# A change to a kernel

A Trainium2 kernel in raw Bass. Each change is traced through the code before it is run; then its result is given, and at the end why.

## The inputs

From the reference program:

~~~python
kernel_name = 'mk_adaln_ffn_d1_seqx_r4_cbbf86'
_drawn_inputs = setup_inputs
def setup_inputs(seed: int=0):
    np.random.seed(seed)
    _w = jnp.asarray
    def _rec_inputs():
        import jax
        import jax.numpy as jnp
        _rk = jax.random.key(seed)
        x = -7.109e-05 + 0.9999 * jax.random.normal(jax.random.fold_in(_rk, 1), (64, 64, 1024), jnp.float32)
        _lenS = 64 - jax.random.randint(jax.random.fold_in(_rk, 7), (64,), 0, max(1, 64 // 4) + 1, jnp.int32)
        _lenS2 = 64 - jax.random.randint(jax.random.fold_in(_rk, 8), (64,), 0, max(1, 64 // 4) + 1, jnp.int32)
        itok_B_0_15 = jax.random.randint(jax.random.fold_in(_rk, 11), (64,), 0, 16, jnp.int32)
        return (x, itok_B_0_15)
    x, itok_B_0_15 = _rec_inputs()
    def _L0_cond_setup():
        import jax, jax.numpy as jnp
        import numpy as np
        B, C, T = (64, 64, 1024)
        S, D = (16, 64)
        key = jax.random.key(seed)
        k1, k2, k3 = jax.random.split(key, 3)
        x = jax.random.normal(k1, (B, C, T), dtype=jnp.float32)
        condition = jax.random.randint(k2, (B,), 0, S, dtype=jnp.int64)
        bound = float(np.sqrt(6.0 / C))
        weights = jax.random.uniform(k3, (S, C, D), dtype=jnp.float32, minval=-bound, maxval=bound)
        return {'x': x, 'condition': condition, 'weights': weights}
    _L0_cond_all = _L0_cond_setup()
    _L0_cond_in = {k: v for k, v in _L0_cond_all.items() if k in ('weights',)}
    del _L0_cond_all
    def _L0_ffn_setup():
        import jax, jax.numpy as jnp
        import numpy as np
        NUM_EXPERTS = 4
        HIDDEN = 1024
        RANK = 8
        ALPHA = 8.0
        SCALE = ALPHA / RANK
        key = jax.random.key(seed)
        ks = jax.random.split(key, 6)
        B, T, H, E, R = (4, 1024, HIDDEN, NUM_EXPERTS, RANK)
        x = jax.random.normal(ks[0], (B, T, H), dtype=jnp.float32)
        W_up = jax.random.normal(ks[1], (H, H), dtype=jnp.float32) / np.sqrt(H)
        gate_w = jax.random.normal(ks[2], (E, H), dtype=jnp.float32) / np.sqrt(H)
        expert_bias = jnp.zeros((E,), dtype=jnp.float32)
        lora_A = jax.random.normal(ks[3], (E, R, H), dtype=jnp.float32) / np.sqrt(H)
        lora_B = jax.random.normal(ks[4], (E, H, R), dtype=jnp.float32) * 0.01
        return {'x': x, 'W_up': W_up, 'gate_w': gate_w, 'expert_bias': expert_bias, 'lora_A': lora_A, 'lora_B': lora_B}
    _L0_ffn_all = _L0_ffn_setup()
    _L0_ffn_in = {k: v for k, v in _L0_ffn_all.items() if k in ('W_up', 'gate_w', 'expert_bias', 'lora_A', 'lora_B')}
    del _L0_ffn_all
    return {'x': x, 'itok_B_0_15': itok_B_0_15, 'L0_cond_weights': _L0_cond_in['weights'], 'L0_ffn_W_up': _L0_ffn_in['W_up'], 'L0_ffn_gate_w': _L0_ffn_in['gate_w'], 'L0_ffn_expert_bias': _L0_ffn_in['expert_bias'], 'L0_ffn_lora_A': _L0_ffn_in['lora_A'], 'L0_ffn_lora_B': _L0_ffn_in['lora_B']}
def setup_inputs(seed=0):
    import zlib
    import numpy as np
    out = dict(_drawn_inputs(seed))
    spreads = {'L0_ffn_expert_bias': (0.0, 0.1)}
    factors = {}
    for name, (base, spread) in spreads.items():
        noise = np.random.default_rng([zlib.crc32(name.encode()), seed]).standard_normal(out[name].shape)
        drawn = base * np.exp(spread * noise) if base else spread * noise
        out[name] = jnp.asarray(drawn.astype(out[name].dtype))
    for name, factor in factors.items():
        out[name] = (out[name] * factor).astype(out[name].dtype)
    return out
~~~

## The kernel

This version passes the check below. Parts that the changes do not touch are left out, as marked.

~~~python
import concourse.bass as bass
from concourse import mybir
from contextlib import ExitStack
def adaln_ffn_kernel(
    nc: bass.Bass,
    x: bass.AP,
    cond_index: bass.AP,
    cond_weights: bass.AP,
    w_up: bass.AP,
    gate_w: bass.AP,
    expert_bias: bass.AP,
    lora_a: bass.AP,
    lora_b: bass.AP,
    out: bass.AP,
):
# ... lines 16 to 21 left out
    B, C, T = x.shape
    S, _, D = cond_weights.shape
    O, _ = w_up.shape
    E, R, _ = lora_a.shape
    P = 128
    KC = T // P
    OC = O // P
    KH = KC // 2
    OH = OC // 2
    HALF = T // 2
    ER = E * R
    GC = E + ER
    BANK = 512
    QUARTER = BANK // 2
    STRIP = 32
# ... lines 37 to 44 left out
    WIDE = BANK + GC
    ctx = ExitStack()
    with ctx:
        def sb(name, shape, dt):
            return ctx.enter_context(nc.sbuf_tensor(name, shape, dt))
        def banks(name, n):
            return ctx.enter_context(nc.psum_tensor(name, [P, n, BANK], fp32))
        def sem(name):
            return ctx.enter_context(nc.semaphore(name))
        w_of, hl = {}, {}
        index_sb = sb("index_sb", [1, B], i32)
        sb("gap_i", [P, ER], fp32)
        raw = ExitStack()
        w_raw = raw.enter_context(nc.sbuf_tensor("w_raw", [P, OH, T], fp32))
        raw.close()
        for op in ("s1", "s4", "s3", "a22", "a11", "a12", "s2"):
            hl[op] = sb("hl_" + op, [P, 2, KH, P], fp32r)
        z_parts = sb("z_parts", [P, 4, ER], fp32)
        z_t = [sb(f"z_t{t}", [P, P], fp32r) for t in range(2)]
        ident = sb("ident", [P, P], fp32)
        zeros = sb("zeros", [P, P], fp32)
        cond_pair = sb("cond_pair", [P, 4, P], fp32)
        x_sb = sb("x_sb", [P, 4, T], fp32)
        lora_b_hl = sb("lora_b_hl", [P, O], fp32r)
        def weight(op):
            return sb("w_" + op, [P, 2, KH, WIDE if op in ROUTED else BANK], fp32r)
        for op in ("s1", "s4", "a22", "a11"):
            w_of[op] = weight(op)
        rank_w = sb("rank_w", [P, E], fp32)
        best = sb("best", [P, 1], fp32)
        ranks = sb("ranks", [P, E], fp32)
        first = sb("first", [P, 1], fp32)
        w_of["a12"] = weight("a12")
        for op in ("s2", "s3"):
            sb("gap_" + op, [P, 32], fp32)
            w_of[op] = weight(op)
        early = ExitStack()
        t_sb = early.enter_context(nc.sbuf_tensor("t_sb", [P, OH, BANK], fp32))
        b12_sb = early.enter_context(nc.sbuf_tensor("b12_sb", [P, OH, BANK], fp32))
        lora_b4 = early.enter_context(nc.sbuf_tensor("lora_b4", [P, OC, 4, ER], fp32))
        lora_b_sb = early.enter_context(nc.sbuf_tensor("lora_b_sb", [P, E, OC, R], fp32))
        router_sb = early.enter_context(nc.sbuf_tensor("router_sb", [GC, T], fp32))
        early.close()
        sb("gap_q", [P, 32], fp32)
        w_q = {n: sb(f"w_q{n}", [P, 2, 2, QUARTER], fp32r) for n in (5, 6, 7)}
        middle = ExitStack()
        rebuilt_b22 = middle.enter_context(nc.sbuf_tensor("rebuilt_b22", [P, 2, 2, 2, QUARTER], fp32))
        middle.close()
        hl_q = {n: sb(f"hl_q{n}", [P, 2, 2, P], fp32r) for n in (5, 6, 3, 7)}
        a22_even = sb("a22_even", [P, BANK], fp32)
        q_sum = {n: sb(f"q_sum{n}", [P, QUARTER], fp32) for n in (5, 6)}
        sb("gap_end", [P, 224], fp32)
        a11 = sb("a11", [P, BANK], fp32)
        a12 = sb("a12", [P, BANK], fp32)
        a21 = sb("a21", [P, BANK], fp32)
        a22 = sb("a22", [P, BANK], fp32)
        s1_sum = sb("s1_sum", [P, BANK], fp32)
        s2_sum = sb("s2_sum", [P, BANK], fp32)
# ... lines 103 to 108 stand in the diff
        bank_c = banks("bank_c", 1)
        y_ps = banks("y_ps", 2)
# ... lines 111 to 116 stand in the diff
        pair_zero = sem("pair_zero")
        pair_loaded = [sem(f"pair_loaded{s}") for s in range(4)]
        index_loaded = sem("index_loaded")
        router_loaded = sem("router_loaded")
        bias_loaded = sem("bias_loaded")
        lora_b_loaded = sem("lora_b_loaded")
        lora_b_copied = sem("lora_b_copied")
        w_up_loaded = [sem(f"w_up_loaded{c}") for c in range(OC)]
        x_loaded = [sem(f"x_loaded{s}") for s in range(4)]
        stored = [sem(f"stored{t}") for t in range(2)]
        piece_stage = {b: [sem(f"{b}_{c}_stage") for c in range(OH)] for b in ("b11", "b21", "b12", "b22")}
        t_stage = {k: [sem(f"t{k}_{c}_stage") for c in range(OH)] for k in (1, 2, 3, 4)}
        gate_stage = sem("gate_stage")
        gate_diff_high = sem("gate_diff_high")
        gate_diff_low = sem("gate_diff_low")
        lora_stage = [sem(f"lora{h}_stage") for h in range(2)]
        y_done = sem("y_done")
        y_summed = sem("y_summed")
        s1_added = sem("s1_added")
        s2_added = sem("s2_added")
        s3_added = sem("s3_added")
        s4_added = sem("s4_added")
        high = {op: sem("high_" + op) for op in OPS}
        low = {op: sem("low_" + op) for op in OPS}
        product_done = {op: sem("product_" + op) for op in OPS}
# ... lines 142 to 191 left out
        TURNED, HIGH, LOW = 1, 2, 3
        FORMED = 1
        WEIGHT_OF = {"b11": "a11", "b21": "a12", "b22": "s4", 1: "s1", 2: "s2", 3: "s3", 4: "a22"}
        BANK_OF = {("b21", 0): (bank_b, 0), ("b11", 0): (bank_y, 0), ("b12", 0): (y_ps, 1),
                   ("b22", 0): (bank_x, 0), "gate": (bank_y, 1), ("b11", 1): (y_ps, 1),
                   ("b21", 1): (bank_x, 1), ("b12", 1): (bank_y, 1), ("b22", 1): (bank_x, 0),
                   ("b11", 2): (bank_y, 1), ("b12", 2): (y_ps, 0), ("b22", 2): (bank_c, 0),
                   ("b11", 3): (y_ps, 0), ("b12", 3): (y_ps, 1), ("b22", 3): (y_ps, 1), "lora0": (bank_c, 0),
                   "lora1": (bank_b, 0), ("b21", 2): (y_ps, 1), ("b21", 3): (y_ps, 0)}
        LAST_TURNED = ("b21", 3)
# ... lines 202 to 204 left out
        def bank_of(name):
            bank, n = BANK_OF[name]
            return bank[:, n, :]
# ... lines 208 to 212 left out
        def t_place(k, c):
            return {1: t_sb[:, c, :], 2: b12_sb[:, c, :], 3: bank_of(("b11", c)), 4: bank_of(("b21", c))}[k]
        def strips(ap, j):
            return ap.rearrange("q (c j n) -> q j c n", j=4, n=STRIP)[:, j, :, :]
        def raw_slot(row):
            return row // OH * 2 + row % 2
        def low_sum(eng, k, c):
            eng.wait_ge(t_stage[k][c], HIGH)
            eng.tensor_tensor(turn_target(WEIGHT_OF[k], c, 1), by_k(t_place(k, c)),
                              turn_target(WEIGHT_OF[k], c, 0).bitcast(fp32), ALU.subtract).then_inc(t_stage[k][c], 1)
# ... lines 223 to 242 left out
        def lora_columns(ap, h):
            return ap.rearrange("q (p j) -> q j p", j=OC)[:, h * OH:(h + 1) * OH, :]
# ... lines 245 to 248 left out
            eng.wait_ge(s1_added, q + 1)
            eng.tensor_tensor(s2_sum[:, :], s1_sum[:, :], a11[:, :], ALU.subtract).then_inc(s2_added, 1)
        def add_s3(eng, q):
            eng.wait_ge(s1_added, q + 1)
            eng.tensor_tensor(a21[:, :], a11[:, :], a21[:, :], ALU.subtract).then_inc(s3_added, 1)
        def add_s4(eng, q):
            eng.wait_ge(s2_added, q + 1)
            eng.wait_ge(low["a12"], q + 1)
            eng.tensor_tensor(a12[:, :], a12[:, :], s2_sum[:, :], ALU.subtract).then_inc(s4_added, 1)
        @block.sync
        def _(sp):
            def load_pair(q, par, t):
                for b in range(2):
                    rows = slice(b * C, (b + 1) * C)
                    index = sp.value_load(index_sb[0:1, bass.ds(4 * q + 2 * t + b, 1)], min_val=0, max_val=S - 1)
                    sp.dma_start(cond_pair[rows, 2 * par + t, b * D:(b + 1) * D],
                                 cond_weights[bass.ds(index, 1), :, :].rearrange("s c d -> (s c) d"))\
                       .then_inc(pair_loaded[2 * par + t], 16)
            def load_first_pair(q, t):
                sp.wait_ge(index_loaded, 16)
                sp.wait_ge(pair_zero, 1)
                load_pair(q, q, t)
            def load_next_pair(q, par, t):
                sp.wait_ge(y_done, 4 * q + 2 * t - 6)
                load_pair(q, par, t)
# ... lines 274 to 280 stand in the diff
            load_w_up(4)
            load_w_up(1)
            sp.dma_start(x_sb[:, 0, :], x_pairs[0]).then_inc(x_loaded[0], 16)
            load_first_pair(0, 0)
            load_w_up(5)
            load_w_up(2)
            load_w_up(6)
            load_first_pair(0, 1)
            sp.dma_start(x_sb[:, 1, :], x_pairs[1]).then_inc(x_loaded[1], 16)
            load_w_up(3)
            load_w_up(7)
            sp.dma_start(lora_b_sb[:, :, :, :], lora_b.rearrange("e (p j) r -> p e j r", p=P)).then_inc(lora_b_loaded, 16)
            load_first_pair(1, 0)
            sp.dma_start(x_sb[:, 2, :], x_pairs[2]).then_inc(x_loaded[2], 16)
            sp.wait_ge(bias_zero, 1)
            sp.dma_start(bias_sb[:, 0:E], expert_bias.rearrange("(a n) -> a n", a=1).to_broadcast([P, E]))\
              .then_inc(bias_loaded, 16)
            load_first_pair(1, 1)
            sp.dma_start(x_sb[:, 3, :], x_pairs[3]).then_inc(x_loaded[3], 16)
            def store(q, par, t, half):
                sp.dma_start(out_pairs[2 * q + t, :, half * BANK:(half + 1) * BANK], x_part(par, t, half))\
                    .then_inc(stored[t], 16)
            def store_quarter(q, par, n):
                cols = slice(BANK + n * QUARTER, BANK + (n + 1) * QUARTER)
                sp.dma_start(out_pairs[2 * q, :, cols], x_sb[:, 2 * par, cols]).then_inc(stored[0], 16)
# ... lines 306 to 334 left out
                    sp.wait_ge(c12_out, q + 1)
                    store_quarter(q, 1, 1)
                else:
                    load_next_pair(q + 2, 1, 0)
                    load_next_pair(q + 2, 1, 1)
                    store_even_rest(q, g)
                    sp.wait_ge(stored[1], 32 * q)
                    sp.dma_start(x_sb[:, 1, :], x_pairs[2 * q + 3]).then_inc(x_loaded[1], 16)
                    store_first_tile(q, 1)
                    store_second_tile(q, 1)
            store_first_tile(0, 0)
            store_second_tile(0, 0)
            load_next_pair(2, 0, 0)
            load_next_pair(2, 0, 1)
            load_next_pair(3, 1, 0)
            load_next_pair(3, 1, 1)
            store_first_tile(1, 1)
            store_second_tile(1, 1)
            in_pairs(sp, even, odd)
            sp.wait_ge(stored[0], 32 * BLOCKS + 16)
            sp.wait_ge(stored[1], 32 * BLOCKS)
        @block.gpsimd
        def _(pool):
            pool.memset(ident[:, :], 0.0).then_inc(ident_zero, 1)
# ... lines 359 to 364 stand in the diff
                pool.memset(rank_w[:, e:e + 1], float(E - e)).then_inc(const_done, 1)
            def spread_lora():
                pool.wait_ge(lora_b_copied, 1)
                pool.tensor_copy(lora_b4[:, :, 1, :], lora_b4[:, :, 0, :])
                pool.tensor_tensor(lora_b4[:, :, 2, :].rearrange("p j (e r) -> p j e r", e=E),
                                   lora_b_sb[:, :, :, :].rearrange("p e j r -> p j e r"),
                                   lora_b4[:, :, 0, :].rearrange("p j (e r) -> p j e r", e=E), ALU.subtract)\
                    .then_inc(lora_b_copied, 1)
                pool.wait_ge(lora_b_copied, 2)
                pool.tensor_copy(lora_b4[:, :, 3, :], lora_b4[:, :, 2, :]).then_inc(lora_b_copied, 1)
            low_sum(pool, 2, 0)
            low_operand(pool, "a12", a12, 0)
            low_operand(pool, "a11", a11, 0)
            low_sum(pool, 2, 1)
            add_s1(pool, 0)
            spread_lora()
            add_s2(pool, 0)
            add_s3(pool, 0)
            low_operand(pool, "s2", s2_sum, 0)
            low_sum(pool, 2, 3)
            add_s4(pool, 0)
            low_operand(pool, "s3", a21, 0)
            low_operand(pool, "s1", s1_sum, 0)
            low_operand(pool, "a22", a22, 0)
# ... lines 389 to 402 left out
            def one(q):
                pool.wait_ge(low["s1"], q)
                for c in range(OH):
                    pool.wait_ge(t_stage[1][c], LOW)
# ... lines 407 to 440 left out
        def _(act):
# ... lines 442 to 447 left out
            def move_first_y(t, h, to):
                act.wait_ge(y_done, Y_AT[t, h])
                act.activation(to[:, :], first_y_bank(t, h), ACT.Copy).then_inc(y_summed, 1)
            def round_operand(op, src, q, used):
                if used:
                    act.wait_ge(product_done[op], q)
                act.activation(hl[op][:, 0, :, :], src[:, :].rearrange("q (k n) -> q k n", n=P), ACT.Copy)\
                   .then_inc(high[op], 1)
            def round_a11(q, used):
                act.wait_ge(y_summed, 4 * q + 1)
                round_operand("a11", a11, q, used)
            def round_a12(q, used):
                act.wait_ge(y_summed, 4 * q + 2)
                round_operand("a12", a12, q, used)
            def round_a22(q, used):
                act.wait_ge(y_summed, 4 * q + 4)
                round_operand("a22", a22, q, used)
            def round_s1(q, used):
                act.wait_ge(s1_added, q + 1)
                round_operand("s1", s1_sum, q, used)
            def round_s2(q, used):
                act.wait_ge(s2_added, q + 1)
                round_operand("s2", s2_sum, q, used)
            def round_s4(q, used):
                act.wait_ge(s4_added, q + 1)
                round_operand("s4", a12, q, used)
            def round_s3(q, used):
                act.wait_ge(s3_added, q + 1)
                round_operand("s3", a21, q, used)
            def round_piece(b, c):
# ... lines 478 to 486 stand in the diff
            def round_gate():
                halves = bank_of("gate")[:, 0:KC * GC].rearrange("q (h k c) -> q h k c", h=2, c=GC)
                act.wait_ge(gate_stage, TURNED)
                act.activation(gate_diff[:, :, :], halves[:, 0], ACT.Copy)
                act.activation(gate_target("a11", 0), halves[:, 0], ACT.Copy)
                act.activation(gate_target("a12", 0), halves[:, 1], ACT.Copy)
                act.activation(gate_target("s2", 0), halves[:, 1], ACT.Copy).then_inc(gate_stage, 1)
            def round_lora():
                act.wait_ge(lora_b_loaded, 16)
                act.activation(lora_b4[:, :, 0, :].rearrange("p j (e r) -> p j e r", e=E).bitcast(fp32r),
                               lora_b_sb[:, :, :, :].rearrange("p e j r -> p j e r"), ACT.Copy).then_inc(lora_b_copied, 1)
            def copy_lora(h):
                act.wait_ge(lora_stage[h], TURNED)
                act.activation(lora_columns(lora_b_hl[:, :], h), bank_of(f"lora{h}").rearrange("q (j p) -> q j p", p=P),
                               ACT.Copy).then_inc(lora_stage[h], 1)
            def round_gate_difference():
                act.wait_ge(gate_stage, LOW)
                act.activation(gate_target("s3", 0), gate_diff[:, :, :], ACT.Copy).then_inc(gate_diff_high, 1)
            def move_first_z(src):
                act.wait_ge(z_turned, 1)
                act.activation(z_t[0][:, :], src, ACT.Copy).then_inc(z_ready, 1)
            def wait_all_turned():
                b, c = LAST_TURNED
                act.wait_ge(piece_stage[b][c], TURNED)
            def move_z(q, par, t, bank):
                act.wait_ge(z_turned, 2 * q + t + 1)
                if not (isinstance(q, int) and q == 0):
                    act.wait_ge(delta22 if t else delta12, q)
                act.activation(z_t[t][:, :], bank[:, 0:P], ACT.Copy).then_inc(z_ready, 1)
            act.wait_ge(ident_done, 1)
# ... lines 517 to 523 stand in the diff
            round_piece("b21", 1)
            round_sum(2, 0)
# ... lines 526 to 539 stand in the diff
            round_sum(3, 1)
            move_first_y(1, 1, a22)
            round_sum(4, 1)
# ... lines 543 to 549 stand in the diff
            copy_lora(0)
            round_s2(0, False)
            copy_lora(1)
            round_sum(3, 3)
            round_sum(2, 3)
            round_piece("b21", 2)
            act.wait_ge(low["a11"], 1)
            act.wait_ge(s2_added, 1)
            act.wait_ge(s3_added, 1)
            move_first_y(2, 0, a11)
            round_sum(1, 1)
            round_sum(3, 2)
            round_piece("b21", 3)
            wait_all_turned()
            round_s3(0, False)
            round_s1(0, False)
            round_s4(0, False)
            round_sum(1, 3)
            round_sum(4, 2)
            act.wait_ge(y_summed, Y_AT[1, 1])
            round_operand("a22", a22, 0, False)
            act.wait_ge(s1_added, 1)
            act.wait_ge(low["s3"], 1)
            move_first_y(3, 0, a21)
            round_sum(1, 0)
# ... lines 575 to 589 left out
            def round_even_a22(q, g):
# ... lines 591 to 595 left out
                act.activation(hl["a22"][:, 0, :, :], by_k(a22_even[:, :]), ACT.Copy).then_inc(high["a22"], 1)
            def round_odd_a22(q, g):
                act.wait_ge(quarter_done, quarters(g, 2))
                act.activation(hl["a22"][:, 0, 2:4, :], two(columns(a22, 1)), ACT.Copy).then_inc(odd_high, 1)
            def round_quarter(n, g):
                act.wait_ge(quarter_sum, sums(g, n))
                act.activation(hl_q[n][:, 0, :, :], two(QUARTER_SUM[n]), ACT.Copy).then_inc(quarter_high, 1)
            def round_fine(n):
                act.wait_ge(fine_sum, FINE_AT[n])
                act.activation(fine_weight(n, 0), FINE_SUM[n], ACT.Copy).then_inc(fine_high, 1)
# ... lines 606 to 658 left out
        def _(pe):
            def wait_y_inputs(q, par, t):
                pe.wait_ge(x_loaded[2 * par + t], 8 * (q - par) + 16)
                pe.wait_ge(pair_loaded[2 * par + t], 16 * (q - par) + 32)
                pe.wait_ge(y_summed, 4 * q + 2 * t)
            def make_y(q, par, t):
                for d in range(2):
                    for j in range(4):
                        for b in range(2):
                            rows = slice(b * C, (b + 1) * C)
                            at = b * D + d * STRIP
                            mm = pe.matmul(y_ps[j * STRIP:(j + 1) * STRIP, b, d * QUARTER:(d + 1) * QUARTER],
                                           cond_pair[rows, 2 * par + t, at:at + STRIP],
                                           strips(x_sb[rows, 2 * par + t, :], j),
                                           start=True, stop=True, tile_position=(b * C, j * STRIP))
                mm.then_inc(y_done, 2)
            def make_first_y(t, h):
                pe.wait_ge(x_loaded[t], 16)
                pe.wait_ge(pair_loaded[t], 32)
                for k in range(KH):
                    mm = pe.matmul(first_y_bank(t, h)[:, k * P:(k + 1) * P],
                                   x_sb[:, t, (h * KH + k) * P:(h * KH + k + 1) * P], cond_pair[:, t, :],
                                   start=True, stop=True)
                mm.then_inc(y_done, 1)
            def turn(b, c):
                row, half = {"b11": (c, 0), "b21": (c, 1), "b12": (OH + c, 0), "b22": (OH + c, 1)}[b]
                pe.wait_ge(w_up_loaded[row], 16)
                for k in range(KH):
# ... lines 687 to 692 stand in the diff
                    mm = pe.transpose(bank_of("gate")[:, k * GC:(k + 1) * GC], router_sb[:, k * P:(k + 1) * P],
                                      ident[0:GC, 0:GC])
                mm.then_inc(gate_stage, 1)
            def turn_lora(h):
                pe.wait_ge(lora_b_copied, 3)
                for j in range(OH):
                    mm = pe.transpose(bank_of(f"lora{h}")[:, j * P:(j + 1) * P],
                                      lora_b4[:, h * OH + j, :, :].rearrange("p n q -> p (n q)"), ident[:, :])
                mm.then_inc(lora_stage[h], 1)
            def wait_piece_read(b, c):
                if b == "b11":
                    pe.wait_ge(t_stage[3][c], LOW)
                elif b == "b21":
                    pe.wait_ge(t_stage[4][c], LOW)
                elif b == "b22":
# ... lines 708 to 714 stand in the diff
                for c in (2 * half, 2 * half + 1):
                    pe.wait_ge(piece_stage[b][c], LOW)
            def wait_sums(k, half):
                for c in (2 * half, 2 * half + 1):
                    pe.wait_ge(t_stage[k][c], LOW)
            def multiply_half(op, n, bank, fresh):
                pe.wait_ge(low[op], 1)
                cols = slice(QUARTER + GC, WIDE) if n else slice(0, QUARTER + GC)
                dst = bank[:, n, 0:QUARTER] if n else bank[:, 0, 0:QUARTER + GC]
                for k in range(KH):
                    for a, b in ((0, 0), (0, 1), (1, 0)):
                        mm = pe.matmul(dst, hl[op][:, a, k, :], w_of[op][:, b, k, cols],
                                       start=(fresh and k == 0 and a + b == 0),
                                       stop=(k == KH - 1 and a == 1), skip_group_check=not fresh)
                if n:
                    mm.then_inc(product_done[op], 1)
            def multiply(op, q, bank, fresh, ahead_of_last=None):
                pe.wait_ge(low[op], q + 1)
                w = w_of[op]
                if op in ROUTED:
                    pieces = [(bank[:, 0, 0:QUARTER + GC], slice(0, QUARTER + GC)),
                              (bank[:, 1, 0:QUARTER], slice(QUARTER + GC, WIDE))]
                elif op == "a22" and not fresh:
                    pieces = [(bank[:, 0, 0:QUARTER], slice(0, QUARTER)),
                              (bank[:, 1, 0:QUARTER], slice(QUARTER, BANK))]
                else:
                    pieces = [(bank[:, 0, :], slice(0, BANK))]
                for k in range(KH):
                    for a, b in ((0, 0), (0, 1), (1, 0)):
                        if ahead_of_last and k == KH - 1 and a == 1:
                            ahead_of_last()
                        for dst, cols in pieces:
                            mm = pe.matmul(dst, hl[op][:, a, k, :], w[:, b, k, cols],
                                           start=(fresh and k == 0 and a + b == 0),
                                           stop=(k == KH - 1 and a == 1), skip_group_check=not fresh)
                mm.then_inc(product_done[op], 1)
            def add_delta(t, dst, src):
                return pe.matmul(dst, z_t[t][:, :], src, start=False, stop=True, skip_group_check=True)
            def add_delta_pair(t, bank):
                for n in range(2):
                    mm = add_delta(t, bank[:, n, 0:QUARTER], lora_b_hl[:, n * QUARTER:(n + 1) * QUARTER])
                return mm
            def turn_z(dst, q, t):
                pe.wait_ge(route_step, ROUTE_STEPS * (2 * q + t + 1))
                pe.transpose(dst, z_parts[:, :, :].rearrange("p n q -> p (n q)"), ident[:, :]).then_inc(z_turned, 1)
# ... lines 760 to 771 left out
                add_delta(1, bank_b[:, 0, :], lora_b_hl[:, BANK:O]).then_inc(delta22, 1)
            def first_delta22():
                pe.wait_ge(p5_out, 1)
                add_delta(1, bank_b[:, 0, :], lora_b_hl[:, BANK:O]).then_inc(delta22, 1)
            def first_delta21():
                add_delta_pair(1, bank_x).then_inc(delta21, 1)
            def turn_second_z(q, pair):
                pe.wait_ge(c11_out, q + 1)
                turn_z(pair[:, 1, 0:P], q, 1)
            def third_product(q, pair):
                pe.wait_ge(low["s4"], q + 1)
                for k in range(KH):
                    if k == KH - 1:
                        turn_second_z(q, pair)
                    for a, b in ((0, 0), (0, 1), (1, 0)):
                        mm = pe.matmul(bank_c[:, 0, :], hl["s4"][:, a, k, :], w_of["s4"][:, b, k, 0:BANK],
                                       start=(k == 0 and a + b == 0), stop=(k == KH - 1 and a == 1))
                mm.then_inc(product_done["s4"], 1)
                delta12_of(q)
            def warm_up(n, bank):
                for _ in range(n):
                    pe.matmul(bank[:, 0:P], zeros[:, :], zeros[:, :], start=True, stop=True)
            pe.wait_ge(zeros_done, 1)
            warm_up(8, bank_x[:, 1, :])
            pe.wait_ge(ident_done, 1)
# ... lines 797 to 803 stand in the diff
            turn("b11", 1)
# ... lines 805 to 811 stand in the diff
            make_first_y(0, 0)
# ... lines 813 to 819 stand in the diff
            wait_piece_read("b12", 2)
            make_first_y(1, 1)
            wait_piece_read("b11", 0)
            wait_pieces("b21", 0)
            pe.wait_ge(gate_stage, LOW)
            multiply_half("a12", 0, bank_y, True)
# ... lines 826 to 832 stand in the diff
            multiply_half("a11", 0, bank_x, True)
            wait_piece_read("b12", 3)
            turn("b22", 3)
            wait_piece_read("b22", 2)
            turn_lora(0)
            wait_piece_read("b21", 1)
            wait_pieces("b11", 1)
            multiply_half("a11", 1, bank_x, True)
            wait_piece_read("b21", 0)
            turn_lora(1)
            pe.wait_ge(lora_stage[0], HIGH)
            make_first_y(2, 0)
            wait_piece_read("b22", 3)
            turn("b21", 2)
            pe.wait_ge(lora_stage[1], HIGH)
            make_first_y(3, 0)
            wait_sums(2, 0)
            pe.wait_ge(p1_out, 1)
            multiply_half("s2", 0, bank_x, False)
            wait_piece_read("b11", 3)
            turn("b21", 3)
            wait_y_moved(2, 0)
            make_first_y(3, 1)
            wait_sums(2, 1)
            multiply_half("s2", 1, bank_x, False)
            wait_piece_read("b11", 2)
            wait_pieces("b21", 1)
# ... lines 860 to 868 left out
            wait_piece_read("b21", 2)
            turn_z(y_ps[:, 1, 0:P], 0, 0)
            wait_y_moved(3, 1)
            wait_pieces("b22", 0)
            wait_pieces("b22", 1)
# ... lines 874 to 930 left out
            def quarter(bank, fresh, left, right):
                for k in range(2):
                    for a, b in ((0, 0), (0, 1), (1, 0)):
                        mm = pe.matmul(bank[:, 0, 0:QUARTER], left[:, a, k, :], right[:, b, k, :],
                                       start=(fresh and k == 0 and a + b == 0), stop=(k == 1 and a == 1),
                                       skip_group_check=not fresh)
                mm.then_inc(quarter_done, 1)
# ... lines 938 to 995 left out
            def last_columns(n):
                dst, cols = y_ps[:, n, 0:QUARTER], slice(n * QUARTER, (n + 1) * QUARTER)
                for k in range(KH):
                    for a, b in ((0, 0), (0, 1), (1, 0)):
                        mm = pe.matmul(dst, hl["s4"][:, a, k, :], w_of["s4"][:, b, k, cols],
                                       start=(k == 0 and a + b == 0), stop=False, skip_group_check=True)
                pe.wait_ge(z_ready, 2 * LAST + 1)
                add_delta(0, dst, lora_b_hl[:, BANK + n * QUARTER:BANK + (n + 1) * QUARTER]).then_inc(delta12, 1)
            def close(q, g, chain, pair):
                pe.wait_ge(y_summed, 4 * q + 4)
                turn_z(y_ps[:, 1, 0:P], q, 0)
                pe.wait_ge(low["s4"], q + 1)
                last_columns(0)
                delta11_of(q, pair)
                pe.wait_ge(u2_out, q + 1)
                multiply("s3", q, chain, False)
                pe.wait_ge(quarter_out, quarters(g, 6))
                q_of_sum(7, g, bank_c, False)
                pe.wait_ge(quarter_out, quarters(g, 3))
                multiply("s1", q, bank_b, True)
                turn_second_z(q, pair)
                pe.wait_ge(quarter_out, quarters(g, 7))
                q4(g)
                pe.wait_ge(u3_out, q + 1)
                second_delta(q, chain)
                last_columns(1)
            one(1)
            in_pairs(pe, even, odd)
        @block.vector
        def _(dve):
            def low_piece(b, c):
                dve.wait_ge(piece_stage[b][c], HIGH)
                dve.tensor_tensor(turn_target(WEIGHT_OF[b], c, 1), by_k(bank_of((b, c))),
# ... lines 1029 to 1039 stand in the diff
                elif k == 3:
                    dve.wait_ge(t_stage[2][c], FORMED)
                    dve.wait_ge(piece_stage["b11"][c], LOW)
                    a, b = t_place(2, c), bank_of(("b11", c))
                else:
                    dve.wait_ge(t_stage[2][c], FORMED)
                    dve.wait_ge(piece_stage["b21"][c], LOW)
                    a, b = bank_of(("b21", c)), t_place(2, c)
                dve.tensor_tensor(t_place(k, c), a, b, ALU.subtract).then_inc(t_stage[k][c], 1)
            def low_gate():
                halves = bank_of("gate")[:, 0:KC * GC].rearrange("q (h k c) -> q h k c", h=2, c=GC)
                dve.wait_ge(gate_stage, HIGH)
                for to, half in (("a11", 0), ("a12", 1), ("s2", 1)):
                    dve.tensor_tensor(gate_target(to, 1), halves[:, half], gate_target(to, 0).bitcast(fp32),
                                      ALU.subtract)
                dve.tensor_tensor(gate_diff[:, :, :], halves[:, 1], gate_diff[:, :, :], ALU.subtract)\
                   .then_inc(gate_stage, 1)
            def low_gate_difference():
                dve.wait_ge(gate_diff_high, 1)
                dve.tensor_tensor(gate_target("s3", 1), gate_diff[:, :, :], gate_target("s3", 0).bitcast(fp32),
                                  ALU.subtract).then_inc(gate_diff_low, 1)
            def scores_of(bank):
                return bank[:, 0, QUARTER:QUARTER + GC]
            def z_sel_of(bank):
                return bank[:, 0, QUARTER + GC:QUARTER + GC + ER]
# ... lines 1065 to 1086 left out
            def high_z(n, bank, used):
# ... lines 1088 to 1090 left out
                dve.tensor_copy(z_parts[:, 0:4:2, :].bitcast(fp32r), twice(z_sel_of(bank))).then_inc(route_step, 1)
            def low_z(n, bank):
                dve.wait_ge(route_step, ROUTE_STEPS * n + 6)
                dve.tensor_tensor(z_parts[:, 1:4:2, :], twice(z_sel_of(bank)), z_parts[:, 0:4:2, :], ALU.subtract)\
# ... lines 1095 to 1123 left out
            def after_p6(q, par):
                dve.wait_ge(product_done["s2"], q + 1)
                add_pair(chains[par], par, 0, 1).then_inc(u2_out, 1)
            def after_p5(q, par):
                dve.wait_ge(product_done["s1"], q + 1)
                dve.wait_ge(u2_out, q + 1)
                add_bank(bank_b, par, 0, 1).then_inc(p5_out, 1)
            def after_delta11(q, par):
                dve.wait_ge(delta11, q + 1)
                add_pair(chains[1 - par], par, 0, 0).then_inc(c11_out, 1)
            def after_p7(q, par):
                dve.wait_ge(product_done["s3"], q + 1)
                score(chains[par], bias_sb)
                add_pair(chains[par], par, 1, 1).then_inc(u3_out, 1)
            def after_delta12(q, par):
                dve.wait_ge(delta12, q + 1)
                dve.wait_ge(p5_out, q + 1)
                add_bank(bank_c, par, 0, 1).then_inc(c12_out, 1)
            def after_delta21(q, par):
                dve.wait_ge(delta21, q + 1)
                add_pair(chains[par], par, 1, 0).then_inc(c21_out, 1)
            def after_delta22(q, par):
                dve.wait_ge(delta22, q + 1)
                dve.wait_ge(u3_out, q + 1)
                add_bank(bank_b, par, 1, 1).then_inc(c22_out, 1)
# ... lines 1149 to 1176 stand in the diff
            form_sum(3, 3)
            dve.wait_ge(bias_loaded, 16)
            dve.wait_ge(const_done, E)
            after_p1(0, 0)
            form_sum(3, 2)
            low_sum(dve, 3, 3)
            low_sum(dve, 2, 2)
            low_piece("b21", 2)
            low_sum(dve, 3, 2)
            low_gate_difference()
            low_piece("b21", 3)
            form_sum(4, 2)
            after_p6(0, 0)
            form_sum(4, 3)
            low_sum(dve, 4, 2)
            score_p2(0, 0)
            route(0, 0, 0, False)
            low_sum(dve, 1, 1)
            low_sum(dve, 1, 3)
            low_sum(dve, 1, 0)
            low_sum(dve, 1, 2)
            low_sum(dve, 4, 3)
            after_p7(0, 0)
            low_operand(dve, "a11", a11, 1)
            after_delta11(0, 0)
# ... lines 1202 to 1208 left out
            def turn_y(q, t, h, to):
                if to is a12:
                    dve.wait_ge(low["s4"], q)
                elif to is a21:
                    dve.wait_ge(low["s3"], q)
                dve.wait_ge(y_done, 4 * q + 2 * t + 2)
                for b in range(2):
                    turned = dve.transpose(
                        to[:, :].rearrange("p (k b d n) -> p b d k n", k=KH, b=2, d=2)[:, b, :, :, :],
                        y_ps[:, b, :].rearrange("p (d h k n) -> p h d k n", d=2, h=2, k=KH)[:, h, :, :, :])
# ... lines 1219 to 1226 left out
            def one(q):
# ... lines 1228 to 1237 left out
                dve.wait_ge(lora_stage[1], HIGH)
                dve.wait_ge(t_stage[1][0], LOW)
                dve.wait_ge(t_stage[1][2], LOW)
# ... lines 1241 to 1296 left out
            def drain(n, g, bank, tile, half, after):
# ... lines 1298 to 1300 left out
                cols = columns(x_sb[:, tile, :], half)
                dve.tensor_tensor(cols, bank[:, 0, 0:QUARTER], cols, ALU.add).then_inc(quarter_out, 1)
# ... lines 1303 to 1362 left out
            def add_columns(q, n):
# ... lines 1364 to 1367 left out
                cols = x_sb[:, 2, BANK + n * QUARTER:BANK + (n + 1) * QUARTER]
                return dve.tensor_tensor(cols, y_ps[:, n, 0:QUARTER], cols, ALU.add)
# ... lines 1370 to 1388 left out
~~~

## The check

Each version is built for the chip and then run in the instruction-level simulator with its race detector on. The run must end, and the outputs must be finite and agree with the reference within bounds. A version can fail by a data race, a semaphore race, a deadlock, NaN or inf, wrong values, a read of memory that it has not written, or a refusal by the build. The simulator fills memory that was never written with NaN and refuses most reads of bytes that still belong to an earlier tile. The race detector takes semaphore waits and drains, with what follows from them, as order. Queue order serves between TensorE's matmuls and transposes, except in the row-tile case below; on another engine it does not order a compute instruction's write after an earlier compute instruction's read, whatever the distance. It also counts as data races, when nothing orders them, two engines on one PSUM bank and 32-partition quadrant, reads included; two matmuls from different row tiles of one tiling mode into one bank and quadrant; and two Pool instructions in which different Q7 cores both read or both write the same 16 partitions, the cores being counted from each operand's start partition. A wait on an engine's compute instruction covers its earlier compute instructions. Most reads of SBUF or PSUM bytes last written under another tensor's name are refused, padding included.

## Change 1, to the kernel above

~~~diff
--- before.py
+++ after.py
@@ -103,6 +103,7 @@
         gate_diff = sb("gate_diff", [P, KH, GC], fp32)
         bias_sb = sb("bias_sb", [P, GC], fp32)
         partial = sb("partial", [P, GC], fp32)
+        neg_ident = z_parts[:, :, :].rearrange("p n q -> p (n q)")
         bank_x = banks("bank_x", 2)
         bank_y = banks("bank_y", 2)
         bank_b = banks("bank_b", 1)
@@ -111,6 +112,8 @@
         chains = [bank_x, bank_y]
         ident_zero = sem("ident_zero")
         ident_done = sem("ident_done")
+        neg_zero = sem("neg_zero")
+        neg_done = sem("neg_done")
         zeros_done = sem("zeros_done")
         const_done = sem("const_done")
         bias_zero = sem("bias_zero")
@@ -274,7 +277,7 @@
             def load_w_up(row):
                 c = row % OH
                 if c >= 2:
-                    for b in ("b11", "b21") if row < OH else ("b12", "b22"):
+                    for b in ("b21", "b12") if row < OH else ("b12", "b22"):
                         sp.wait_ge(piece_stage[b][c - 2], TURNED)
                 sp.dma_start(w_raw[:, raw_slot(row), :], w_up[row * P:(row + 1) * P, :]).then_inc(w_up_loaded[row], 16)
             load_w_up(0)
@@ -359,6 +362,10 @@
             pool.wait_ge(ident_zero, 1)
             pool.affine_select(out=ident[:, :], in_=ident[:, :], compare_op=ALU.not_equal, fill=1.0,
                                base=0, pattern=[[-1, P]], channel_multiplier=1).then_inc(ident_done, 1)
+            pool.memset(neg_ident, 0.0).then_inc(neg_zero, 1)
+            pool.wait_ge(neg_zero, 1)
+            pool.affine_select(out=neg_ident, in_=neg_ident, compare_op=ALU.not_equal, fill=-1.0,
+                               base=0, pattern=[[-1, P]], channel_multiplier=1).then_inc(neg_done, 1)
             pool.memset(bias_sb[:, :], 0.0).then_inc(bias_zero, 1)
             pool.memset(cond_pair[:, :, :], 0.0).then_inc(pair_zero, 1)
             for e in range(E):
@@ -478,9 +485,9 @@
                 act.wait_ge(piece_stage[b][c], TURNED)
                 act.activation(turn_target(WEIGHT_OF[b], c, 0), by_k(bank_of((b, c))), ACT.Copy)\
                    .then_inc(piece_stage[b][c], 1)
-            def copy_b12(c):
+            def copy_t1(c):
                 act.wait_ge(piece_stage["b12"][c], TURNED)
-                act.activation(b12_sb[:, c, :], bank_of(("b12", c)), ACT.Copy).then_inc(piece_stage["b12"][c], 1)
+                act.activation(t_place(1, c), bank_of(("b12", c)), ACT.Copy).then_inc(t_stage[1][c], 1)
             def round_sum(k, c):
                 act.wait_ge(t_stage[k][c], FORMED)
                 act.activation(turn_target(WEIGHT_OF[k], c, 0), by_k(t_place(k, c)), ACT.Copy).then_inc(t_stage[k][c], 1)
@@ -517,7 +524,7 @@
             act.activation(z_t[0][:, :], ident[:, :], ACT.Copy)
             round_piece("b21", 0)
             round_piece("b11", 0)
-            copy_b12(0)
+            copy_t1(0)
             round_piece("b22", 0)
             round_gate()
             round_piece("b11", 1)
@@ -526,14 +533,14 @@
             move_first_y(0, 1, a12)
             act.wait_ge(y_summed, Y_AT[0, 1])
             round_operand("a12", a12, 0, False)
-            copy_b12(1)
+            copy_t1(1)
             round_piece("b22", 1)
             move_first_y(0, 0, a11)
             round_gate_difference()
             round_sum(3, 0)
             act.wait_ge(y_summed, Y_AT[0, 0])
             round_operand("a11", a11, 0, False)
-            copy_b12(2)
+            copy_t1(2)
             round_sum(2, 1)
             round_piece("b11", 2)
             move_first_y(1, 0, a21)
@@ -543,7 +550,7 @@
             round_piece("b22", 2)
             round_lora()
             round_piece("b11", 3)
-            copy_b12(3)
+            copy_t1(3)
             round_sum(2, 2)
             round_sum(4, 0)
             round_piece("b22", 3)
@@ -687,6 +694,16 @@
                     mm = pe.transpose(bank_of((b, c))[:, k * P:(k + 1) * P],
                                       w_raw[:, raw_slot(row), half * HALF + k * P:half * HALF + (k + 1) * P], ident[:, :])
                 mm.then_inc(piece_stage[b][c], 1)
+            def form_t1(c):
+                pe.wait_ge(w_up_loaded[c], 16)
+                pe.wait_ge(w_up_loaded[OH + c], 16)
+                pe.wait_ge(neg_done, 1)
+                for k in range(KH):
+                    dst = bank_of(("b12", c))[:, k * P:(k + 1) * P]
+                    cols = slice(k * P, (k + 1) * P)
+                    pe.matmul(dst, w_raw[:, raw_slot(OH + c), cols], ident[:, :], start=True, stop=False)
+                    mm = pe.matmul(dst, w_raw[:, raw_slot(c), cols], neg_ident, start=False, stop=True)
+                mm.then_inc(piece_stage["b12"][c], 1)
             def turn_gate():
                 pe.wait_ge(router_loaded, 32)
                 for k in range(KC):
@@ -708,7 +725,7 @@
                     pe.wait_ge(piece_stage[b][c], LOW)
                     pe.wait_ge(t_stage[2][c], FORMED)
                 else:
-                    pe.wait_ge(piece_stage[b][c], HIGH)
+                    pe.wait_ge(t_stage[1][c], FORMED)
             def wait_y_moved(t, h):
                 pe.wait_ge(y_summed, Y_AT[t, h])
             def wait_pieces(b, half):
@@ -797,7 +814,7 @@
             turn("b21", 0)
             turn("b11", 0)
             warm_up(2, bank_x[:, 1, :])
-            turn("b12", 0)
+            form_t1(0)
             turn("b22", 0)
             turn_gate()
             wait_piece_read("b12", 0)
@@ -805,7 +822,7 @@
             turn("b21", 1)
             make_first_y(0, 1)
             pe.wait_ge(gate_stage, LOW)
-            turn("b12", 1)
+            form_t1(1)
             wait_piece_read("b22", 0)
             turn("b22", 1)
             wait_y_moved(0, 1)
@@ -813,7 +830,7 @@
             wait_piece_read("b12", 1)
             turn("b11", 2)
             wait_y_moved(0, 0)
-            turn("b12", 2)
+            form_t1(2)
             turn("b22", 2)
             wait_piece_read("b22", 1)
             make_first_y(1, 0)
@@ -826,7 +843,7 @@
             wait_y_moved(1, 1)
             turn("b11", 3)
             wait_piece_read("b11", 1)
-            turn("b12", 3)
+            form_t1(3)
             wait_y_moved(1, 0)
             wait_pieces("b11", 0)
             pe.wait_ge(gate_stage, LOW)
@@ -1029,11 +1046,7 @@
                                   turn_target(WEIGHT_OF[b], c, 0).bitcast(fp32), ALU.subtract)\
                    .then_inc(piece_stage[b][c], 1)
             def form_sum(k, c):
-                if k == 1:
-                    dve.wait_ge(piece_stage["b12"][c], HIGH)
-                    dve.wait_ge(piece_stage["b11"][c], HIGH)
-                    a, b = b12_sb[:, c, :], bank_of(("b11", c))
-                elif k == 2:
+                if k == 2:
                     dve.wait_ge(t_stage[1][c], FORMED)
                     dve.wait_ge(piece_stage["b22"][c], HIGH)
                     a, b = bank_of(("b22", c)), t_place(1, c)
@@ -1149,28 +1162,24 @@
             dve.memset(zeros[:, :], 0.0).then_inc(zeros_done, 1)
             low_piece("b21", 0)
             low_piece("b11", 0)
-            form_sum(1, 0)
             low_piece("b22", 0)
             form_sum(2, 0)
             low_gate()
             form_sum(3, 0)
             low_piece("b11", 1)
             low_piece("b21", 1)
-            form_sum(1, 1)
             low_piece("b22", 1)
             form_sum(2, 1)
             form_sum(4, 0)
             form_sum(3, 1)
             low_sum(dve, 3, 0)
             form_sum(4, 1)
-            form_sum(1, 2)
             low_sum(dve, 3, 1)
             low_piece("b11", 2)
             low_sum(dve, 4, 1)
             form_sum(2, 2)
             low_piece("b22", 2)
             low_piece("b11", 3)
-            form_sum(1, 3)
             low_sum(dve, 4, 0)
             form_sum(2, 3)
             low_piece("b22", 3)
~~~

### Trace

1. The hunks in order.
- `neg_ident` becomes a flat view of `z_parts` ([128, 4, 32] as [128, 128] fp32).
- Two semaphores are added, `neg_zero` and `neg_done`.
- `load_w_up` for rows 2 and 3 waits on b21 and b12 instead of b11 and b21.
- Pool fills `neg_ident` with a memset and an affine_select.
- `copy_b12` becomes `copy_t1`. It writes `t_sb` and increments `t_stage[1][c]`, at four call sites.
- PE gains `form_t1(c)`, which replaces `turn("b12", c)` four times.
- `wait_piece_read("b12", c)` now waits on `t_stage[1][c]`.
- DVE loses branch k == 1 of `form_sum` and its four calls.

2. Values. `turn("b12", c)` transposed row OH+c, half 0, columns k*128 to k*128+127. `form_t1` issues `pe.matmul(dst, w_raw[:, raw_slot(OH + c), cols], ident...)`, which is w.T @ I, the same transpose. It then issues `w_raw[:, raw_slot(c), cols]` against `neg_ident`, which gives minus the transpose of row c, half 0, that is minus b11. The sum is b12 - b11, exactly the old `a, b = b12_sb, bank b11` subtraction. For c = 2, slots 0 and 2 hold rows 2 and 6; for c = 3, slots 1 and 3 hold rows 3 and 7. The signs and halves agree.

3. Does accumulation survive four groups in one bank? For k = 0 the start clears the bank's bits and sets columns 0-127; the second matmul finds them set and adds. For k = 1 the start clears the whole bank's bits again, but columns 0-127 are complete, and the Trainium skill's PSUM page says that only bits are cleared, not data. k = 3 ends the same way. No other group is left open in `y_ps` 0, `y_ps` 1 or `bank_y` 1 at those calls: the users there are closed transposes and first-y groups. All tiles are full 128 rows, so no row tiles mix. The operands are fp32 in SBUF, as in `make_first_y`.

4. Who writes `neg_ident` before PE reads it? The Pool memset increments `neg_zero`, Pool waits for 1, the affine_select puts -1 on the diagonal and increments `neg_done`, and `form_t1` waits for 1. Both run on the same 128 partitions with the wait between them. The name is `z_parts` throughout.

5. Can DVE's `high_z` overwrite `z_parts` while `form_t1(3)` still reads it? The first route call passes `used` as False, so its own guard may be absent. DVE earlier runs `form_sum(2, 3)`, which waits `t_stage[1][3]` FORMED. That comes from ACT `copy_t1(3)`, which waits `piece_stage["b12"][3]`, raised by the last matmul of `form_t1(3)`. `route(0, 0, 0, False)` stands after it in the DVE program, so this wait orders the write.

6. Raw slots. Row 2 goes to slot 0 and overwrites row 0, now read by b11 0, b21 0 and `form_t1(0)`. The wait covers b21 and b12. PE issues b21 0, b11 0, `form_t1(0)`, and the Trainium skill's TensorE page says matmuls complete in program order, so b12's increment covers b11 as well. Row 3 overwrites row 1: PE issues b11 1, b21 1, `form_t1(1)`, with the same result. Rows 6 and 7 keep waits on b12 and b22.

7. Do the new SP waits close a cycle? SP order is 0, 4, 1, x0, pair 0, 5, 2, 6, pair 1, x1, 3, 7. Row 2 waits for `form_t1(0)`, which needs rows 0 and 4 and `neg_done`, all earlier. Row 3 waits for `form_t1(1)`, which needs rows 1 and 5, the first y of tile 0, the gate result and the release of b12 0. None of these needs row 3 or 7. Rows 2 and 3 are already waited for by `turn("b11", 2)` and `turn("b11", 3)` before `form_t1(2)` and `form_t1(3)`. No cycle appears in the printed lines.

8. Stage counts. `t_stage[1][c]`: `copy_t1` gives 1, `round_sum` waits 1 and gives 2, `low_sum` waits 2 and gives 3. The old producer also gave 1. `piece_stage["b12"][c]` now stops at 1, and the printed waits on it ask TURNED = 1; the two HIGH waits went with the hunks. Left-out lines that might wait on it are not visible.

9. Bank reuse. `y_ps` 1 passes from b12 0 to `turn("b11", 1)` after `wait_piece_read("b12", 0)`, now `t_stage[1][0]` >= 1, which is raised by the very ACT read of that bank. `bank_y` 1 holds the gate until `gate_stage` LOW, then `form_t1(1)`, then b11 2 behind `wait_piece_read("b12", 1)`. `y_ps` 0 goes to `make_first_y(1, 1)` after b12 2, and `y_ps` 1 to b22 3 after b12 3. DVE never reads the b12 data in a bank, so ACT and PE are its only parties, and each handover is waited for.

10. The removed `form_sum(1, c)` carried waits on b12 HIGH and b11 HIGH. Does anything lean on them? `form_sum(2, c)` waits `t_stage[1]` and b22 HIGH; `form_sum(3, c)` waits b11 LOW, which implies HIGH, before it overwrites the b11 bank. Its write of `b12_sb` no longer has an earlier reader or writer to respect, and DVE becomes the first writer of those bytes before `round_sum(2, c)` reads them.

11. Overlaps. `w_raw` is 16 KiB, under `hl` of s1, s4, s3, a22 at 4 KiB each. Their first writes follow `wait_all_turned`, on b21 3, which PE issues after every `form_t1`. `t_sb` is first written by ACT; its overlay is guarded by the `t_stage[1][c]` LOW waits in `one`, which also follow DVE's `form_sum(2, c)` reads.

12. Weighing. The riskiest new access is the reuse of `z_parts` as a constant that PE reads late, closed by `t_stage[1][3]` in `form_sum(2, 3)`; next is slot 0 and 1 reuse, closed by the b12 wait. No fault is met on the printed lines, so the forecast is that the version runs through with the same values to rounding, the remaining doubt lying in left-out lines.

Verdict before the run: it passes the check (chance of passing: 88 in 100).

### Result

The version passed the check. It also gave the right result on a Trainium2 chip.

## Why change 1 passed

A near version was refused by the build:

~~~text
AssertionError: ran out of SBUF while allocating tensor neg_ident (dt.float32[128, 128]); need 512B, have 240B (base=229104, top=229344)
  line 1395, in kernel: adaln_ffn_kernel(nc, *args)
  line 106, in adaln_ffn_kernel: neg_ident = sb("neg_ident", [P, P], fp32)
  line 49, in sb: return ctx.enter_context(nc.sbuf_tensor(name, shape, dt))
~~~

From that version to this one:

~~~diff
--- before.py
+++ after.py
@@ -104,5 +104,5 @@
         bias_sb = sb("bias_sb", [P, GC], fp32)
         partial = sb("partial", [P, GC], fp32)
-        neg_ident = sb("neg_ident", [P, P], fp32)
+        neg_ident = z_parts[:, :, :].rearrange("p n q -> p (n q)")
         bank_x = banks("bank_x", 2)
         bank_y = banks("bank_y", 2)
@@ -363,7 +363,7 @@
             pool.affine_select(out=ident[:, :], in_=ident[:, :], compare_op=ALU.not_equal, fill=1.0,
                                base=0, pattern=[[-1, P]], channel_multiplier=1).then_inc(ident_done, 1)
-            pool.memset(neg_ident[:, :], 0.0).then_inc(neg_zero, 1)
+            pool.memset(neg_ident, 0.0).then_inc(neg_zero, 1)
             pool.wait_ge(neg_zero, 1)
-            pool.affine_select(out=neg_ident[:, :], in_=neg_ident[:, :], compare_op=ALU.not_equal, fill=-1.0,
+            pool.affine_select(out=neg_ident, in_=neg_ident, compare_op=ALU.not_equal, fill=-1.0,
                                base=0, pattern=[[-1, P]], channel_multiplier=1).then_inc(neg_done, 1)
             pool.memset(bias_sb[:, :], 0.0).then_inc(bias_zero, 1)
@@ -703,5 +703,5 @@
                     cols = slice(k * P, (k + 1) * P)
                     pe.matmul(dst, w_raw[:, raw_slot(OH + c), cols], ident[:, :], start=True, stop=False)
-                    mm = pe.matmul(dst, w_raw[:, raw_slot(c), cols], neg_ident[:, :], start=False, stop=True)
+                    mm = pe.matmul(dst, w_raw[:, raw_slot(c), cols], neg_ident, start=False, stop=True)
                 mm.then_inc(piece_stage["b12"][c], 1)
             def turn_gate():
~~~

PE needs a 512-byte row per partition for the negative identity (128 fp32 values). The line `neg_ident = z_parts[:, :, :].rearrange("p n q -> p (n q)")` adds no space: `z_parts` is 4 x 32 fp32, also 512 bytes. The near version allocated `sb("neg_ident", [P, P], fp32)`, and the message says it needed 512B with 240B left (229344 - 229104). That rule is the builder's, from the message.

Sharing brings a lifetime risk: DVE's `high_z` later overwrites bytes that PE reads as a constant. The code closes it. `form_t1(3)` ends with the increment of `piece_stage["b12"][c]`; `copy_t1` waits for it and raises `t_stage[1][c]`; `form_sum(2, 3)` waits for that, and stands before `route(0, 0, 0, False)` on DVE. The fill is ordered before PE's reads by `neg_done`. The run passed in the simulator, and the result was right on a chip.

The trace in hindsight. The forecast was right. Step 5 decided it: it follows the wait from the last `form_t1` to DVE's first overwrite of `z_parts`. Step 4 closes the fill, step 6 the reuse of the raw slots. No step that the forecast rests on is false. In step 3, "All tiles are full 128 rows" holds for `form_t1` but not for the gate's transposes into `bank_y` 1, which read GC = 36 rows of `router_sb`; the wait for `gate_stage` LOW before `form_t1(1)` keeps the two apart. The trace saw the flat view in step 1 but did not say that it adds no SBUF, which is what the near version's refusal turns on. Step 8 left open waits on `piece_stage["b12"]` in left-out lines, and step 9 placed `make_first_y(1, 1)` in `y_ps` 0 though `first_y_bank` is left out; the pass settles that neither breaks the check.

To carry over. When a new constant is laid over an existing tile because SBUF is full, check that the sizes match and that the tile's first ordinary write waits, through a chain of semaphores, for the constant's last read.
